# A change to a kernel

A Trainium2 kernel in raw Bass. Each change is traced through the code before it is run; then its result is given, and at the end why.

## The inputs

The reference program's inputs, by name, type and shape:

~~~text
x: float32 [16, 256, 256]
ctx_1024: float32 [16, 256, 256]
mask_BxS2_if1: int32 [16, 256]
L0_attn_w_gate: float32 [512, 256]
L0_attn_w_down: float32 [256, 512]
L0_attn_w_a: float32 [256, 256]
L0_attn_w_i: float32 [256, 256]
L0_attn_w_v: float32 [256, 256]
L0_attn_decay_bias: float32 [256]
L0_attn_g_pre: float32 [256]
L0_attn_g_post: float32 [256]
L0_xattn_Wq: float32 [256, 256]
L0_xattn_bq: float32 [256]
L0_xattn_Wk: float32 [256, 256]
L0_xattn_bk: float32 [256]
L0_xattn_Wv: float32 [256, 256]
L0_xattn_bv: float32 [256]
L0_xattn_Wo: float32 [256, 256]
L0_xattn_bo: float32 [256]
L0_ffn_k0: bool [512, 1024]
L0_ffn_k1: bool [1024, 1024]
L0_ffn_k2: bool [1024, 256]
L0_ffn_s0: float32 []
L0_ffn_s1: float32 []
L0_ffn_s2: float32 []
~~~

## The kernel

This version passes the check below. Parts that the changes do not touch are left out, as marked.

~~~python
from contextlib import ExitStack
import numpy as np
import concourse.bass as bass
from concourse import mybir
F32 = mybir.dt.float32
BF16 = mybir.dt.bfloat16
F16 = mybir.dt.float16
U8 = mybir.dt.uint8
I32 = mybir.dt.int32
ALU = mybir.AluOpType
ACT = mybir.ActivationFunctionType
AX = mybir.AxisListType
RADD = bass.bass_isa.ReduceOp.add
P = 128
NB, S, D = 16, 256, 256
H, DH = 16, 16
F_GATE = 512
F_FFN = 1024
CHUNK = 64
T = 512
G = NB * S // T
NT = T // P
CT = D // P
SEQS = T // S
HG = 4
NHG = H // HG
VW = 32
PARTS_Q = (0, 0, 1, 0, 2, 1)
PARTS_K = (0, 1, 0, 2, 0, 1)
R_MASK = len(PARTS_Q) * DH
R_MAX = R_MASK + 1
K_SCORE = R_MASK + 1
K_SHIFTED = R_MASK + 3
ROUND = 12582912.0
NEG = -3.3895313892515355e38
U_SCALE = 1e10
W1_SCALE = 1.0 / 16.0
A_ITEMS = (
# ... lines 39 to 52 left out
B_ITEMS = (
# ... lines 54 to 59 left out
C_ITEMS = (
# ... lines 61 to 64 left out
ORDER = """
# ... lines 66 to 75 left out
TAIL = 2
def interleave(*stages):
    upcoming = [next(s, None) for s in stages]
    for step in ORDER:
        for i, s in enumerate(stages):
            if upcoming[i] == step:
                upcoming[i] = next(s, None)
    assert upcoming == [None] * len(stages), upcoming
class Count:
    def __init__(self, sem, per, primed=False):
        self.sem, self.per, self.base = sem, per, int(primed)
    def at(self, g, k):
        assert self.base + k > 0
        return self.sem, g * self.per + (self.base + k)
class Ring:
    def __init__(self, items, slots, full, free):
        assert len(items) % slots == 0
        self.where, n_full, n_free = {}, [0] * slots, [0] * slots
        self.readers = {(name, k): readers for name, k, readers in items}
        for n, (name, k, readers) in enumerate(items):
            s = n % slots
            self.where[(name, k)] = (s, n_full[s], n_free[s])
            n_full[s] += 1
            n_free[s] += readers
        self.full = [Count(x, n) for x, n in zip(full, n_full)]
        self.free = [Count(x, n, primed=True) for x, n in zip(free, n_free)]
    def slot(self, name, k=0):
        return self.where[(name, k)][0]
    def full_sem(self, name, k=0):
        return self.full[self.slot(name, k)].sem
    def free_sem(self, name, k=0):
        return self.free[self.slot(name, k)].sem
    def empty(self, g, name, k=0):
        s, _, freed = self.where[(name, k)]
        return self.free[s].at(g, freed)
    def filled(self, g, name, k=0):
        s, filled, _ = self.where[(name, k)]
        return self.full[s].at(g, filled + 1)
    def read(self, g, name, k=0):
        s, _, freed = self.where[(name, k)]
        return self.free[s].at(g, freed + self.readers[(name, k)])
def build(nc, A, out):
    with ExitStack() as ctx:
        def sb(name, shape, dt):
            return ctx.enter_context(nc.sbuf_tensor(name, shape, dt))
        def sem(name):
            return ctx.enter_context(nc.semaphore(name))
        def count(name, per, primed=False):
            return Count(sem(name), per, primed)
        bankA = ctx.enter_context(nc.psum_tensor("bankA", [P, 512], F32))
        bankV = ctx.enter_context(nc.psum_tensor("bankV", [P, 512], F32))
        slotB = [ctx.enter_context(nc.psum_tensor(f"slotB{i}", [P, 1024], F32)) for i in range(2)]
        slotC = [ctx.enter_context(nc.psum_tensor(f"slotC{i}", [P, 512], F32)) for i in range(2)]
# ... lines 129 to 131 left out
        w_kv = sb("w_kv", [P, CT, 2 * D], F32)
        w_q = sb("w_q", [P, CT, D], F32)
        w_o = sb("w_o", [P, CT, D], F32)
        w_0 = sb("w_0", [P, CT, F_FFN], F16)
        w_1 = sb("w_1", [P, F_FFN // P, F_FFN], F16)
        w_2 = sb("w_2", [P, F_FFN // P, D], F16)
        ident = sb("ident", [P, P], F32)
        rows = sb("rows", [P, 6, D], F32)
        g_pre, g_post, bk, bq, bv, bo = (rows[:, i, :] for i in range(6))
        rope = sb("rope", [P, 2, 2, DH], F32)
        dbias = sb("dbias", [P, CT], F32)
        svec = sb("svec", [P, 3], F32)
        cst = sb("cst", [P, 8], F32)
        neg_round, one1 = cst[:, 0:1], cst[:, 1:2]
        half4 = sb("half4", [P, NT], F32)
        one4 = sb("one4", [P, NT], F32)
        wstat = sb("wstat", [P, 8, 5], F32)
        wsk = wstat[:, 6, :]
        fsc = sb("fsc", [P, 12], F32)
        x = sb("x", [P, NT, D], F32)
        x2r = x
        xg = sb("xg", [P, NT, D], F32)
        iv = sb("iv", [P, NT, D], F32)
        ya = sb("ya", [P, NT, D], F32)
        av = sb("av", [P, CT, T], F32)
        sq = sb("sq", [P, CT, T], F32)
        rec = sb("rec", [P, CT, T], F32)
        sg = sb("sg", [P, NT, F_GATE], F32)
        u = sg[:, 0:2, :]
        restart = sb("restart", [P, CT, T], F32)
        xqT = sb("xqT", [P, CT, T], BF16)
        sqT = rec[:, :, :].rearrange("p c t -> p (c t)").bitcast(BF16).rearrange("p (k t) -> p k t", t=T)
        x1 = sb("x1", [P, NT, D], F32)
        xb = x1
        x1T = iv[:, :, :].rearrange("p n d -> p (n d)").rearrange("p (c t) -> p c t", t=T)
        cT = sb("cT", [P, CT, T], F32)
        kb, kt1, kt2 = (b[:, :, :].rearrange("p c t -> p (c t)").rearrange("p (n d) -> p n d", n=NT)
                        for b in (av, sq, rec))
        qb, qt1, qt2 = ya, iv, xg
        part01 = sg[:, 2:4, :].rearrange("p n f -> p (n f)").bitcast(BF16)\
            .rearrange("p (i c t) -> p i c t", i=2, t=T)
        part = [part01[:, 0], part01[:, 1], xqT]
        rest = sg[:, 0:2, :]
        v_aug = sb("v_aug", [P, NT, H, VW], F32)
        q_st = sb("q_st", [P, H, T], BF16)
        k_st = sb("k_st", [P, H, T], BF16)
        st = sb("st", [P, 24, NT], F32)
        bn = sb("bn", [P, NT, 6], F32)
        mv = sb("mv", [P, NT, 2], F32)
        rstd = sb("rstd", [P, NT], F32)
        idle = sb("idle", [P, 66], F32)
        prime = sb("prime", [1, 16], F32)
        junk = sb("junk", [P, D], BF16)
        nmax = sb("nmax", [P, P], F32)
        m_hi = sb("m_hi", [NT * H, P], BF16)
        m_lo = sb("m_lo", [NT * H, P], BF16)
        pr = [sb(f"pr{i}", [P, 2, HG, S], F32) for i in range(2)]
        oS = sb("oS", [P, NHG, T], F32)
        rden = sb("rden", [P, NT, H], F32)
        oN = sb("oN", [P, NT, D], F32)
        oT = oS[:, 0:CT, :]
        x2 = sb("x2", [P, NT, D], F32)
        bn2 = sb("bn2", [P, NT, 6], F32)
        mv2 = sb("mv2", [P, NT, 2], F32)
        rstd2 = sb("rstd2", [P, NT], F32)
        xh = sb("xh", [P, CT, T], F16)
        xl = sb("xl", [P, CT, T], F16)
        h0h = sb("h0h", [P, F_FFN // P, T], F16)
        h0l = sb("h0l", [P, F_FFN // P, T], F16)
        h1h = sb("h1h", [P, F_FFN // P, T], F16)
        h1l = sb("h1l", [P, F_FFN // P, T], F16)
        y = x2
        bn3 = sb("bn3", [P, NT, 6], F32)
        mv3 = sb("mv3", [P, NT, 2], F32)
        rstd3 = sb("rstd3", [P, NT], F32)
        w5 = q_st[:, :, :].rearrange("p h t -> p (h t)").bitcast(F32)[:, 0:3 * CT * D + 2 * CT * F_GATE]
        SPLIT5 = [0, CT * D, 2 * CT * D, 3 * CT * D, 3 * CT * D + CT * F_GATE, 3 * CT * D + 2 * CT * F_GATE]
        k8 = k_st[:, :, :].rearrange("p h t -> p (h t)").bitcast(U8)
        n0, n1, n2 = 2 * CT * F_FFN, (F_FFN // P) * F_FFN, (F_FFN // P) * D
        k0_8 = k8[:, 0:n0].rearrange("p (k n) -> p k n", n=F_FFN)
        k1_8 = k8[:, n0:n0 + n1].rearrange("p (k n) -> p k n", n=F_FFN)
        k2_8 = k8[:, n0 + n1:n0 + n1 + n2].rearrange("p (k n) -> p k n", n=D)
        mask_s = oS[0:NB, 0, 0:S].bitcast(I32)
        mneg = oS[0:NB, 1, 0:S // 2].bitcast(BF16)
        scr = nc.dram_tensor("scr", [2, 3, D, T], BF16).ap()
        mscr = nc.dram_tensor("mscr", [NB * S], BF16).ap()
        wt_in = sem("wt_in")
        w_in = sem("w_in")
        prep = sem("prep")
        prep_sum = sem("prep_sum")
        consts = sem("consts")
        m_out = sem("m_out")
        ready = sem("ready")
        ringA = Ring(A_ITEMS, 1, [sem("a_full")], [sem("a_free")])
        ringB = Ring(B_ITEMS, 2, [sem("b_full0"), sem("b_full1")], [sem("b_free0"), sem("b_free1")])
        ringC = Ring(C_ITEMS, 2, [sem("c_full0"), sem("c_full1")], [sem("c_free0"), sem("c_free1")])
        x_in = count("x_in", 16)
        c_in = count("c_in", 16)
        ssq1 = count("ssq1", NT, primed=True)
        mx1 = count("mx1", 1)
        sc1 = count("sc1", 1)
        q1 = count("q1", NT)
        ig_s = count("ig_s", NT)
        sq_s = count("sq_s", 1)
        rec_s = count("rec_s", CT * SEQS)
        ssq2 = count("ssq2", NT, primed=True)
        mx2 = count("mx2", 1)
        sc2 = count("sc2", 1)
        q2 = count("q2", NT)
        mx3 = count("mx3", 1)
        sc3 = count("sc3", 1)
        q3 = count("q3", NT)
        mv_s = count("mv_s", 1)
        rstd_s = count("rstd_s", 1)
        x1_s = count("x1_s", NT, primed=True)
        xb_s = count("xb_s", 1)
        kb_s = count("kb_s", NT, primed=True)
        kr_s = count("kr_s", 1)
        qr_s = count("qr_s", 1)
        hi_s = count("hi_s", 2 * CT)
        ml_s = count("ml_s", 2, primed=True)
        parts_out = count("parts_out", 2 * 3 * 16, primed=True)
        st_in = count("st_in", (len(PARTS_Q) + len(PARTS_K) + 1) * 16)
        pv_done = count("pv_done", SEQS * NHG, primed=True)
        pv_free = count("pv_free", SEQS * NHG, primed=True)
        mhi_s = count("mhi_s", 1)
        max_in = count("max_in", 2 * NT * 16, primed=True)
        mv2_s = count("mv2_s", 1)
        rstd2_s = count("rstd2_s", 1)
        x2_s = count("x2_s", NT)
        xh_s = count("xh_s", 1)
        h0h_s = count("h0h_s", F_FFN // P)
        h1h_s = count("h1h_s", F_FFN // P)
        mv3_s = count("mv3_s", 1)
        rstd3_s = count("rstd3_s", 1)
        y_s = count("y_s", NT)
        out_s = count("out_s", 16, primed=True)
        dA = sem("dA")
        dB = sem("dB")
        dC = sem("dC")
        aA = sem("aA")
        pA = sem("pA")
        pB = sem("pB")
        pC = sem("pC")
        N_WIN = 11 * 16
        primed = ringA.free + ringB.free + ringC.free + [
            ssq1, ssq2, ml_s, parts_out, pv_done, pv_free, max_in, out_s, x1_s, kb_s]
        x_v = A["x"].rearrange("(n p) d -> p n d", p=P)
        cT_v = A["ctxT"].rearrange("(c p) t -> p c t", p=P)
        out_v = out.rearrange("(n p) d -> p n d", p=P)
        block = ctx.enter_context(nc.Block())
        @block.sync
        def _(sp):
            def load(dst, src, arrived=None):
                sp.dma_start(dst, src).then_inc(arrived or w_in, 16)
            for i, name in enumerate(("waT", "wiT", "wvT")):
                load(w5[:, SPLIT5[i]:SPLIT5[i + 1]].rearrange("p (k n) -> p k n", n=D),
                     A[name].rearrange("(k p) n -> p k n", p=P), wt_in)
            load(w5[:, SPLIT5[3]:SPLIT5[4]].rearrange("p (k n) -> p k n", n=F_GATE),
                 A["wgT"].rearrange("(k p) n -> p k n", p=P), wt_in)
            load(w5[:, SPLIT5[4]:SPLIT5[5]].rearrange("p (k n) -> p k n", n=D),
                 A["wdT"].rearrange("(k p) n -> p k n", p=P), wt_in)
            load(mask_s, A["mask"])
            load(svec[:, :], A["svec"])
            load(k0_8, A["k0"].rearrange("(k p) n -> p k n", p=P))
            load(k1_8, A["k1"].rearrange("(k p) n -> p k n", p=P))
            load(k2_8, A["k2"].rearrange("(k p) n -> p k n", p=P))
            load(rows[:, :, :], A["rows"])
            load(rope[:, :, :, :], A["rope"])
            load(dbias[:, :], A["dbias"])
            load(w_kv[:, :, :], A["wkvT"].rearrange("(k p) n -> p k n", p=P))
            load(w_q[:, :, :], A["wqT"].rearrange("(k p) n -> p k n", p=P))
            load(w_o[:, :, :], A["woT"].rearrange("(k p) n -> p k n", p=P))
            def snap(v):
                return v if isinstance(v, int) else sp.snap(v)
            def load_x(g):
                tile, token = snap(g * NT), snap(g * T)
                x_free, c_free = (snap(g * c.per + 1) for c in (x1_s, kb_s))
                sp.wait_ge(x1_s.sem, x_free)
                sp.dma_start(x[:, :, :], x_v[:, bass.ds(tile, NT), :]).then_inc(x_in.sem, 16)
                sp.wait_ge(kb_s.sem, c_free)
                sp.dma_start(cT[:, :, :], cT_v[:, :, bass.ds(token, T)]).then_inc(c_in.sem, 16)
            def stack(g, n):
                if n == 0:
                    sp.wait_ge(*pv_done.at(g, 0))
                sp.wait_ge(*ml_s.at(g, n + 1))
                for i in range(3):
                    sp.dma_start(scr[n, i].rearrange("(c p) t -> p c t", p=P), part[i][:, :, :])\
                        .then_inc(parts_out.sem, 16)
                if n == 0:
                    sp.dma_start(k_st[R_MASK:R_MASK + 1, :, :],
                                 mscr[bass.ds(g * T, T)].rearrange("(o t) -> o t", o=1)
                                 .unsqueeze(1).broadcast_to([1, H, T])).then_inc(st_in.sem, 16)
                sp.wait_ge(*parts_out.at(g, 3 * 16 * (n + 1)))
                dst, which = ((k_st, PARTS_K), (q_st, PARTS_Q))[n]
                for s, i in enumerate(which):
                    sp.dma_start(dst[DH * s:DH * (s + 1), :, :],
                                 scr[n, i].rearrange("(h d) t -> d h t", d=DH)).then_inc(st_in.sem, 16)
            def max_rows(g):
                sp.wait_ge(*ringB.read(g, "maxT"))
                for r, m in ((R_MAX, m_hi), (R_MAX + 1, m_lo)):
                    for n in range(NT):
                        sp.dma_start(q_st[r:r + 1, :, n * P:(n + 1) * P], m[n * H:(n + 1) * H, :])\
                          .then_inc(max_in.sem, 16)
            def store(g):
                tile, full = snap(g * NT), snap(g * y_s.per + NT)
                sp.wait_ge(y_s.sem, full)
                sp.dma_start(out_v[:, bass.ds(tile, NT), :], y[:, :, :]).then_inc(out_s.sem, 16)
            load_x(0)
            sp.wait_ge(ready, 2)
            sp.dma_start(mscr.rearrange("(b s) -> b s", s=S), mneg).then_inc(m_out, 16)
            sp.wait_ge(m_out, 16)
            load_x(1)
            stack(0, 0)
            stack(0, 1)
            max_rows(0)
            load_x(2)
            stack(1, 0)
            stack(1, 1)
            with sp.Fori(1, G - 2) as g:
                max_rows(g)
                store(g - 1)
                load_x(g + 2)
                stack(g + 1, 0)
                stack(g + 1, 1)
            max_rows(G - 2)
            store(G - 3)
            stack(G - 1, 0)
            stack(G - 1, 1)
            max_rows(G - 1)
            store(G - 2)
            store(G - 1)
            sp.wait_ge(out_s.sem, G * 16 + 1)
        @block.gpsimd
        def _(pool):
            pool.memset(ident[:, :], 0.0).then_inc(consts, 1)
            pool.memset(cst[:, 0:1], -ROUND)
            pool.memset(cst[:, 1:2], 1.0)
            pool.memset(half4[:, :], -0.5)
            pool.memset(one4[:, :], -1.0)
            pool.memset(restart[:, :, :], 0.0)
            pool.memset(nmax[:, :], 0.0)
            pool.memset(idle[:, :], 0.0)
            pool.memset(v_aug[:, :, :, :], 1.0)
            for i, c in enumerate(primed):
                pool.memset(prime[:, i:i + 1], 0.0).then_inc(c.sem, 1)
            pool.wait_ge(consts, 1)
            pool.affine_select(out=ident[:, :], in_=ident[:, :], compare_op=ALU.not_equal, fill=1.0,
                               base=0, pattern=[[-1, P]], channel_multiplier=1).then_inc(consts, 1)
            pool.wait_ge(prep, 5)
            pool.partition_all_reduce(wstat[:, 1, :], wstat[:, 0, :], P, RADD).then_inc(prep_sum, 1)
            pool.wait_ge(prep, 17)
            pool.partition_all_reduce(wstat[:, 4, :], wstat[:, 3, :], P, RADD).then_inc(prep_sum, 1)
            pool.wait_ge(w_in, N_WIN)
            def spare():
                spares[0] = spares[0] % 64 + 1
                pool.tensor_tensor(idle[:, spares[0]:spares[0] + 1], idle[:, 0:1], idle[:, 0:1], ALU.add)
            spares = [0]
            N_PA, N_PB, N_PC = 15, 2, 2
            k = {"A": 0, "B": 0, "C": 0}
            def link(g, stage, ins):
                s, n = {"A": (pA, N_PA), "B": (pB, N_PB), "C": (pC, N_PC)}[stage]
                ins.then_inc(s, 1)
                k[stage] += 1
                pool.wait_ge(s, g * n + k[stage])
                spare()
            def inv_root(g, stage, dst, src, scale, eps):
                link(g, stage, pool.tensor_scalar(dst, src, scale, eps, ALU.mult, ALU.add))
                link(g, stage, pool.tensor_tensor(dst, dst, half4[:, :], ALU.pow))
            def factors(g, ssq, mx, base, scales):
                n, xs, rc, c = (st[:, base + i, :] for i in range(4))
                if ssq is None:
                    link(g, "A", pool.tensor_scalar(xs, mx, 1e-5, None, ALU.max))
                else:
                    inv_root(g, "A", n, ssq, 1.0 / D, 1e-6)
                    link(g, "A", pool.tensor_tensor(xs, n, mx, ALU.mult))
                    link(g, "A", pool.tensor_scalar(xs, xs, 1e-5, None, ALU.max))
                for i, j in enumerate(scales):
                    pool.tensor_scalar(st[:, base + 4 + i, :], xs, wsk[:, j:j + 1], None, ALU.mult)
                link(g, "A", pool.tensor_tensor(rc, xs, one4[:, :], ALU.pow))
                if ssq is not None:
                    link(g, "A", pool.tensor_tensor(rc, rc, n, ALU.mult))
                return pool.tensor_scalar(c, rc, 127.0, None, ALU.mult)
            def a_stats1(g):
                pool.wait_ge(*ssq1.at(g, NT))
                spare()
                pool.wait_ge(*mx1.at(g, 1))
                spare()
                factors(g, st[:, 0, :], st[:, 1, :], 2, (0, 1, 2)).then_inc(sc1.sem, 1)
            def a_stats2(g):
                pool.wait_ge(*ssq2.at(g, NT))
                spare()
                pool.wait_ge(*mx2.at(g, 1))
                spare()
                factors(g, st[:, 9, :], st[:, 10, :], 11, (3,)).then_inc(sc2.sem, 1)
            def a_stats3(g):
                pool.wait_ge(*mx3.at(g, 1))
                spare()
                factors(g, None, st[:, 16, :], 17, (4,)).then_inc(sc3.sem, 1)
            def a_norm(g):
                pool.wait_ge(*mv_s.at(g, 1))
                spare()
                link(g, "A", pool.tensor_scalar(rstd[:, :], mv[:, :, 1], 1.0, 1e-5, ALU.mult, ALU.add))
                pool.tensor_tensor(rstd[:, :], rstd[:, :], half4[:, :], ALU.pow).then_inc(rstd_s.sem, 1)
            def a_bias(g):
                pool.wait_ge(*ringA.filled(g, "x1T", CT - 1))
                spare()
                pool.tensor_tensor(xb[:, :, :], x1[:, :, :],
                                   bo.unsqueeze(1).broadcast_to([P, NT, D]), ALU.add).then_inc(xb_s.sem, 1)
            def b_norm(g):
                pool.wait_ge(*mv2_s.at(g, 1))
                spare()
                link(g, "B", pool.tensor_scalar(rstd2[:, :], mv2[:, :, 1], 1.0, 1e-5, ALU.mult, ALU.add))
                link(g, "B", pool.tensor_tensor(rstd2[:, :], rstd2[:, :], half4[:, :], ALU.pow))
                pool.tensor_copy(rstd2[:, :], rstd2[:, :]).then_inc(rstd2_s.sem, 1)
            def c_norm(g):
                pool.wait_ge(*mv3_s.at(g, 1))
                spare()
                link(g, "C", pool.tensor_scalar(rstd3[:, :], mv3[:, :, 1], 1.0, 1e-5, ALU.mult, ALU.add))
                link(g, "C", pool.tensor_tensor(rstd3[:, :], rstd3[:, :], half4[:, :], ALU.pow))
                pool.tensor_copy(rstd3[:, :], rstd3[:, :]).then_inc(rstd3_s.sem, 1)
# ... lines 453 to 465 left out
            def stages_bc(g):
                yield "bn2"
                k["B"] = 0
                b_norm(g)
                assert k["B"] == N_PB, k
            def tail(g):
                yield "bn3"
                k["C"] = 0
                c_norm(g)
                assert k["C"] == N_PC, k
            interleave(stage_a(0))
            interleave(stage_a(1), stages_bc(0))
            with pool.Fori(1, G - 1) as g:
                interleave(stage_a(g + 1), stages_bc(g), tail(g - 1))
            interleave(stages_bc(G - 1), tail(G - 2))
            interleave(tail(G - 1))
        @block.scalar
        def _(act):
            N_AA = 1
            k = {"A": 0}
            act.wait_ge(w_in, N_WIN)
            act.wait_ge(consts, 2)
            def link(g, ins):
                ins.then_inc(aA, 1)
                k["A"] += 1
                act.wait_ge(aA, g * N_AA + k["A"])
            def a_squares1(g):
                act.wait_ge(*x_in.at(g, 16))
                for n in range(NT):
                    act.wait_ge(*ssq1.at(g, n))
                    act.activation(junk[:, :], x[:, n, :], ACT.Square, accum_out=st[:, 0, n:n + 1])\
                       .then_inc(ssq1.sem, 1)
            def a_unround(g, name, c, dst):
                act.wait_ge(*ringA.filled(g, name, c))
                act.activation(dst, bankA[:, :], ACT.Identity, bias=neg_round).then_inc(ringA.free_sem(name, c), 1)
            def a_gates(g):
                for n in range(NT):
                    yield f"iv{n}"
                    if n == 0:
                        act.wait_ge(*sc1.at(g, 1))
                    act.wait_ge(*ringA.filled(g, "iv", n))
                    act.activation(iv[:, n, :], bankA[:, 0:D], ACT.Sigmoid, scale=st[:, 7, n:n + 1])\
                       .then_inc(ig_s.sem, 1)
                    if n % 2:
                        yield f"a{n // 2}"
                        act.wait_ge(*ringA.filled(g, "a", n // 2))
                        for m in (n - 1, n):
                            ins = act.activation(ya[:, m, :], bankA[:, D * (m % 2):D * (m % 2) + D],
                                                 ACT.Copy, scale=st[:, 6, m:m + 1])
                        ins.then_inc(ringA.free_sem("a", n // 2), 1)
            def a_decay(g):
                for c in range(CT):
                    yield f"aT{c}"
                    act.wait_ge(*ringA.filled(g, "aT", c))
                    ins = act.activation(av[:, c, :], bankA[:, :], ACT.Sigmoid, bias=dbias[:, c:c + 1])
                    ins.then_inc(ringA.free_sem("aT", c), 1)
                yield "sq"
                act.wait_ge(*ringA.read(g, "aT", CT - 1))
                link(g, act.activation(sq[:, :, :], av[:, :, :], ACT.Square))
                act.activation(sq[:, :, :], sq[:, :, :], ACT.Sqrt, scale=-1.0, bias=one1).then_inc(sq_s.sem, 1)
            def a_squares2(g):
                for p in range(2):
                    yield f"rec{p}"
                    act.wait_ge(*ringA.filled(g, "rec", p))
                    for e in range(2):
                        n = 2 * p + e
                        act.wait_ge(*ssq2.at(g, n))
                        ins = act.activation(junk[:, :], bankA[:, D * e:D * e + D], ACT.Square,
                                             accum_out=st[:, 9, n:n + 1])
                        ins.then_inc(ssq2.sem, 1)
            def a_silu(g):
                for n in range(NT):
                    yield f"gate{n}"
                    if n == 0:
                        act.wait_ge(*sc2.at(g, 1))
                    act.wait_ge(*ringA.filled(g, "gate", n))
                    ins = act.activation(sg[:, n, :], bankA[:, :], ACT.Silu, scale=st[:, 15, n:n + 1])
                    ins.then_inc(ringA.free_sem("gate", n), 1)
            def a_x1T(g):
                for c in range(CT):
                    yield f"x1T{c}"
                    act.wait_ge(*ringA.filled(g, "x1T", c))
                    act.activation(x1T[:, c, :], bankA[:, :], ACT.Copy).then_inc(ringA.free_sem("x1T", c), 1)
            def a_first_part(g, n):
                for c in range(CT):
                    yield f"{('krT', 'qrT')[n]}{c}"
                    if c == 0:
                        act.wait_ge(*parts_out.at(g, 3 * 16 * n))
                    act.wait_ge(*ringA.filled(g, ("krT", "qrT")[n], c))
                    act.activation(part[0][:, c, :], bankA[:, :], ACT.Copy).then_inc(hi_s.sem, 1)
            def b_max_rows(g):
                act.wait_ge(*max_in.at(g, 0))
                act.wait_ge(*ringB.filled(g, "maxT"))
                act.activation(m_hi[:, :], slotB[ringB.slot("maxT")][0:NT * H, 0:P], ACT.Copy)\
                   .then_inc(mhi_s.sem, 1)
            def b_exp(g):
                for i in range(SEQS * NHG):
                    yield f"exp{i}"
                    act.wait_ge(*pv_done.at(g, max(i - 1, 0)))
                    for c in range(2):
                        act.wait_ge(*ringB.filled(g, "shifted", 2 * i + c))
                        ins = act.activation(pr[i % 2][:, c, :, :].rearrange("p h s -> p (h s)"),
                                             slotB[ringB.slot("shifted", 2 * i + c)][:, :], ACT.Exp,
                                             scale=DH ** -0.5)
                        ins.then_inc(ringB.free_sem("shifted", 2 * i + c), 1)
                    if i >= 1:
                        b_values(g, i - 1)
                yield "values"
                b_values(g, SEQS * NHG - 1)
            def b_values(g, i):
                act.wait_ge(*pv_done.at(g, i + 1))
                b, hg = divmod(i, NHG)
                act.activation(oS[:, hg, b * S:(b + 1) * S], bankV[:, 0:S], ACT.Copy).then_inc(pv_free.sem, 1)
            def b_oT(g):
                act.wait_ge(*ringB.filled(g, "oT"))
                act.activation(oT[:, :, :].rearrange("p c t -> p (c t)"),
                                             slotB[ringB.slot("oT")][:, :], ACT.Copy).then_inc(ringB.free_sem("oT"), 1)
            def b_xh(g):
                act.wait_ge(*ringB.filled(g, "x2T"))
                act.activation(xh[:, :, :].rearrange("p c t -> p (c t)"),
                               slotB[ringB.slot("x2T")][:, :], ACT.Copy).then_inc(xh_s.sem, 1)
            def c_first_part(g, name, m, dst, done):
                act.wait_ge(*ringC.filled(g, name, m))
                act.activation(dst[:, m, :], slotC[ringC.slot(name, m)][:, :], ACT.Relu).then_inc(done.sem, 1)
            def stage_a(g):
                yield "scale"
                k["A"] = 0
                a_squares1(g)
                for c in range(CT):
                    yield f"xqT{c}"
                    if c == 0:
                        act.wait_ge(*parts_out.at(g, 0))
                    a_unround(g, "xqT", c, xqT[:, c, :])
                yield from a_gates(g)
                yield from a_decay(g)
                yield from a_squares2(g)
                for c in range(CT):
                    yield f"rqT{c}"
                    a_unround(g, "rqT", c, xqT[:, c, :])
                yield from a_silu(g)
                for c in range(F_GATE // P):
                    yield f"sqT{c}"
                    a_unround(g, "sqT", c, sqT[:, c, :])
                yield from a_x1T(g)
                yield from a_first_part(g, 0)
                yield from a_first_part(g, 1)
                assert k["A"] == N_AA, k
            def stages_bc(g):
                yield "max"
                b_max_rows(g)
                yield from b_exp(g)
                yield "oT"
                b_oT(g)
                yield "x2T"
                b_xh(g)
                for m in range(F_FFN // P):
                    yield f"l0_{m}"
                    c_first_part(g, "l0", m, h0h, h0h_s)
                for m in range(TAIL):
                    yield f"l1_{m}"
                    c_first_part(g, "l1", m, h1h, h1h_s)
            def tail(g):
                for m in range(TAIL, F_FFN // P):
                    yield f"l1_{m}.3"
                    c_first_part(g, "l1", m, h1h, h1h_s)
            interleave(stage_a(0))
            interleave(stage_a(1), stages_bc(0))
            with act.Fori(1, G - 1) as g:
                interleave(stage_a(g + 1), stages_bc(g), tail(g - 1))
            interleave(stages_bc(G - 1), tail(G - 2))
            interleave(tail(G - 1))
        @block.tensor
        def _(pe):
# ... lines 639 to 641 left out
            def a_transpose(g, name, c, src):
                pe.wait_ge(*ringA.empty(g, name, c))
                for n in range(NT):
                    ins = pe.transpose(bankA[:, n * P:(n + 1) * P], src[:, n, c * P:(c + 1) * P], ident[:, :])
                ins.then_inc(ringA.full_sem(name, c), 1)
            def a_project(g, name, k, out_cols, w, cols, xT, tiles):
                pe.wait_ge(*ringA.empty(g, name, k))
                kt = xT.shape[1]
                for i, n in enumerate(tiles):
                    for c in range(kt):
                        ins = pe.matmul(bankA[:, i * out_cols:(i + 1) * out_cols],
                                        xT[:, c, n * P:(n + 1) * P], w[:, c, cols[0]:cols[1]],
                                        start=c == 0, stop=c == kt - 1)
                ins.then_inc(ringA.full_sem(name, k), 1)
# ... lines 656 to 677 left out
            def a_recurrence(g):
                for p in range(2):
                    yield f"rec{p}"
                    if p == 0:
                        pe.wait_ge(*rec_s.at(g, CT * SEQS))
                    pe.wait_ge(*ringA.empty(g, "rec", p))
                    for e in range(2):
                        for c in range(CT):
                            n = 2 * p + e
                            ins = pe.transpose(bankA[:, e * D + c * P:e * D + (c + 1) * P],
                                               rec[:, c, n * P:(n + 1) * P], ident[:, :])
                    ins.then_inc(ringA.full_sem("rec", p), 1)
# ... lines 690 to 736 left out
            def b_scores(g):
                for n in range(NT):
                    b = n // 2
                    for hg in range(NHG):
                        un = n * NHG + hg
                        yield f"score{un}"
                        if un == 0:
                            pe.wait_ge(*st_in.at(g, st_in.per))
                        pe.wait_ge(*ringB.empty(g, "score", un))
                        dst = slotB[ringB.slot("score", un)]
                        for j in range(HG):
                            h = hg * HG + j
                            ins = pe.matmul(dst[:, j * S:(j + 1) * S], q_st[0:K_SCORE, h, n * P:(n + 1) * P],
                                            k_st[0:K_SCORE, h, b * S:(b + 1) * S], start=True, stop=True)
                        ins.then_inc(ringB.full_sem("score", un), 1)
            def b_max_transpose(g):
                for un in (NT * NHG - 2, NT * NHG - 1):
                    pe.wait_ge(*ringB.read(g, "score", un))
                pe.wait_ge(*ringB.empty(g, "maxT"))
                ins = pe.transpose(slotB[ringB.slot("maxT")][:, 0:P], nmax[:, :], ident[:, :])
                ins.then_inc(ringB.full_sem("maxT"), 1)
            def b_shifted(g, i):
                b, hg = divmod(i, NHG)
                for c in range(2):
                    pe.wait_ge(*ringB.empty(g, "shifted", 2 * i + c))
                    dst = slotB[ringB.slot("shifted", 2 * i + c)]
                    n = 2 * b + c
                    for j in range(HG):
                        h = hg * HG + j
                        ins = pe.matmul(dst[:, j * S:(j + 1) * S], k_st[0:K_SHIFTED, h, n * P:(n + 1) * P],
                                        q_st[0:K_SHIFTED, h, b * S:(b + 1) * S], start=True, stop=True)
                    ins.then_inc(ringB.full_sem("shifted", 2 * i + c), 1)
            def b_weighted(g, i):
                b, hg = divmod(i, NHG)
                pe.wait_ge(*pv_free.at(g, i))
                for c in range(2):
                    pe.wait_ge(*ringB.read(g, "shifted", 2 * i + c))
                    for j in range(HG):
                        ins = pe.matmul(bankV[j * VW:(j + 1) * VW, 0:S], v_aug[:, 2 * b + c, hg * HG + j, :],
                                        pr[i % 2][:, c, j, :], start=c == 0, stop=c == 1,
                                        tile_position=(0, j * VW))
                ins.then_inc(pv_done.sem, 1)
            def b_attend(g):
                for i in range(SEQS * NHG):
                    yield f"exp{i}"
                    if i == 0:
                        pe.wait_ge(*max_in.at(g, max_in.per))
                    b_shifted(g, i)
                    if i >= 1:
                        b_weighted(g, i - 1)
                yield "values"
                b_weighted(g, SEQS * NHG - 1)
# ... lines 789 to 826 left out
            def c_layer(g, name, m, w, parts, kt, quarters=1):
                dst = slotC[ringC.slot(name, m)]
                for i, (a, c) in enumerate((a, c) for c in range(kt) for a in parts):
                    if i % (2 * kt // quarters) == 0:
                        yield f"{name}_{m}" + (f".{i * quarters // (2 * kt)}" if quarters > 1 else "")
                    if i == 0:
                        pe.wait_ge(*ringC.empty(g, name, m))
                    ins = pe.matmul(dst[:, :], w[:, c, m * P:(m + 1) * P], a[:, c, :],
                                    start=i == 0, stop=i == 2 * kt - 1)
                ins.then_inc(ringC.full_sem(name, m), 1)
# ... lines 837 to 865 left out
            def tail(g):
                for m in range(TAIL, F_FFN // P):
                    yield from c_layer(g, "l1", m, w_1, (h0h, h0l), F_FFN // P, quarters=4)
                for p in range(2):
                    yield from c_last_layer(g, p)
            def stage_a(g):
                yield from a_quantized(g)
                yield from a_recurrence(g)
                yield from a_network(g)
                yield from a_qkv(g)
            def stages_bc(g):
                yield from b_scores(g)
                yield "max"
                b_max_transpose(g)
                yield from b_attend(g)
                yield from b_project(g)
                yield from c_all(g)
# ... lines 883 to 890 left out
        def _(dve):
            steps = [0]
            def prepared(ins):
                steps[0] += 1
                ins.then_inc(prep, 1)
            def settle(ins=None):
                if ins is not None:
                    prepared(ins)
                dve.wait_ge(prep, steps[0])
# ... lines 900 to 911 left out
            for i in range(5):
                prepared(dve.tensor_reduce(wstat[:, 3, i:i + 1], w5s[i], AX.X, ALU.add,
                                           apply_absolute_value=True))
            assert steps[0] == 17
            dve.wait_ge(prep_sum, 2)
# ... lines 917 to 934 left out
            N = {"A": 15, "B": 8, "C": 4}
            chain = {"A": dA, "B": dB, "C": dC}
            k = {"A": 0, "B": 0, "C": 0}
            def mark(stage, ins):
                ins.then_inc(chain[stage], 1)
                k[stage] += 1
            def link(g, stage, ins=None):
                if ins is not None:
                    mark(stage, ins)
                dve.wait_ge(chain[stage], g * N[stage] + k[stage])
            def bank2(b):
                return b[:, :].rearrange("p (n d) -> p n d", d=D)
            def over_tokens(row, n):
                return row.unsqueeze(1).broadcast_to([P, n, D])
            def a_scale(g):
                dve.wait_ge(*x_in.at(g, 16))
                link(g, "A", dve.tensor_tensor(xg[:, :, :], x[:, :, :], over_tokens(g_pre, NT), ALU.mult))
                dve.tensor_reduce(st[:, 1, :], xg[:, :, :], AX.X, ALU.max, apply_absolute_value=True)\
                   .then_inc(mx1.sem, 1)
            def a_round(g, src, factor, ready_, done):
                dve.wait_ge(*ready_.at(g, 1))
                for n in range(NT):
                    dve.tensor_scalar(src[:, n, :], src[:, n, :], st[:, factor, n:n + 1], ROUND,
                                      ALU.mult, ALU.add).then_inc(done.sem, 1)
            def a_gated_value(g):
                for n in range(NT):
                    yield f"iv{n}"
                    dve.wait_ge(*ig_s.at(g, n + 1))
                    ins = dve.scalar_tensor_tensor(iv[:, n, :], bankA[:, D:2 * D], st[:, 8, n:n + 1],
                                                   iv[:, n, :], ALU.mult, ALU.mult)
                    ins.then_inc(ringA.free_sem("iv", n), 1)
# ... lines 966 to 978 left out
                                               ALU.mult))
                link(g, "A", dve.tensor_tensor_scan(u.rearrange(flat), av[:, :, :].rearrange(flat),
                                                    restart[:, :, :].rearrange(flat), 0.0, ALU.mult, ALU.max))
                dve.wait_ge(*ringA.read(g, "ivT", CT - 1))
                link(g, "A", dve.scalar_tensor_tensor(u, u, 1.0, sq[:, :, :], ALU.min, ALU.mult))
                yield "recur"
                for c in range(CT):
                    for b in range(SEQS):
                        t = slice(b * S, (b + 1) * S)
                        dve.tensor_tensor_scan(rec[:, c, t], av[:, c, t], u[:, c, t], 0.0, ALU.mult, ALU.add)\
                           .then_inc(rec_s.sem, 1)
            def a_residual(g):
                for p in range(2):
                    yield f"rec{p}"
                    n = slice(2 * p, 2 * p + 2)
                    dve.wait_ge(*ssq2.at(g, 2 * p + 2))
                    mark("A", dve.tensor_tensor(xg[:, n, :], bank2(bankA), over_tokens(g_post, 2), ALU.mult))
                    ins = dve.scalar_tensor_tensor(x2r[:, n, :], x[:, n, :], 2.0, bank2(bankA),
                                                   ALU.mult, ALU.add)
                    ins.then_inc(ringA.free_sem("rec", p), 1)
                link(g, "A")
                dve.wait_ge(*ringA.read(g, "rec", 1))
                dve.tensor_reduce(st[:, 10, :], xg[:, :, :], AX.X, ALU.max, apply_absolute_value=True)\
                   .then_inc(mx2.sem, 1)
            def a_gate_max(g):
                for n in range(NT):
                    yield f"gate{n}"
                    dve.wait_ge(*ringA.read(g, "gate", n))
                    ins = dve.tensor_reduce(st[:, 16, n:n + 1], sg[:, n, :], AX.X, ALU.max,
                                            apply_absolute_value=True)
                ins.then_inc(mx3.sem, 1)
            def normalize(g, stage, src, bn_, mv_, done, rstd_, ready_, dst, out_sem, last):
                for n in range(NT):
                    mark(stage, dve.bn_stats(bn_[:, n, :], src[:, n, :]))
                link(g, stage)
                dve.memset(idle[:, 65:66], 0.0)
                for n in range(NT):
                    ins = dve.bn_aggr(mv_[:, n, :], bn_[:, n, :])
                ins.then_inc(done.sem, 1)
                yield last
                dve.wait_ge(*done.at(g, 1))
                dve.wait_ge(*ready_.at(g, 1))
                for n in range(NT):
                    dve.tensor_scalar(dst[:, n, :], src[:, n, :], mv_[:, n, 0:1], rstd_[:, n:n + 1],
                                      ALU.subtract, ALU.mult).then_inc(out_sem.sem, 1)
            def a_down(g):
                for p in range(2):
                    yield f"down{p}"
                    dve.wait_ge(*ringA.filled(g, "down", p))
                    for e in range(2):
                        n = 2 * p + e
                        ins = dve.scalar_tensor_tensor(x2r[:, n, :], bankA[:, e * D:(e + 1) * D],
                                                       st[:, 21, n:n + 1], x2r[:, n, :], ALU.mult, ALU.add)
                    ins.then_inc(ringA.free_sem("down", p), 1)
            def rotate(g, b, t1, t2):
                for n in range(NT):
                    cos = rope[:, 0, n % 2, :].unsqueeze(1).broadcast_to([P, H, DH])
                    bh = b[:, n, :].rearrange("p (h d) -> p h d", d=DH)
                    dve.tensor_tensor(t1[:, n, :].rearrange("p (h d) -> p h d", d=DH), bh, cos, ALU.mult)
                    for e in range(2):
                        sin = rope[:, 1, n % 2, e::2].unsqueeze(1).broadcast_to([P, H, DH // 2])
                        o = t2[:, n, :].rearrange("p (h d) -> p h d", d=DH)
                        ins = dve.tensor_tensor(o[:, :, e::2], bh[:, :, 1 - e::2], sin, ALU.mult)
                link(g, "A", ins)
                return dve.tensor_tensor(t1[:, :, :], t1[:, :, :], t2[:, :, :], ALU.add)
            def a_kv(g, n):
                dve.wait_ge(*ringA.filled(g, "kv", n))
                dve.tensor_tensor(kb[:, n, :], bankA[:, 0:D], bk, ALU.add).then_inc(kb_s.sem, 1)
                ins = dve.tensor_tensor(v_aug[:, n, :, 0:DH],
                                        bankA[:, D:2 * D].rearrange("p (h d) -> p h d", d=DH),
                                        bv.rearrange("p (h d) -> p h d", d=DH), ALU.add)
                ins.then_inc(ringA.free_sem("kv", n), 1)
            def a_q(g, p):
                dve.wait_ge(*ringA.filled(g, "q", p))
                ins = dve.tensor_tensor(qb[:, 2 * p:2 * p + 2, :], bank2(bankA), over_tokens(bq, 2), ALU.add)
                ins.then_inc(ringA.free_sem("q", p), 1)
            def a_parts(g, i, c):
                if c == 0 and i:
                    dve.wait_ge(*ml_s.at(g, 1))
                dve.wait_ge(*hi_s.at(g, CT * i + c + 1))
                ins = dve.tensor_tensor(rest[:, c, :], bankA[:, :], part[0][:, c, :], ALU.subtract)
                ins.then_inc(ringA.free_sem(("krT", "qrT")[i], c), 1)
                if c == CT - 1:
                    if i:
                        dve.wait_ge(*parts_out.at(g, 3 * 16))
                    dve.wait_ge(*ringA.read(g, ("krT", "qrT")[i], CT - 1))
                    link(g, "A", dve.tensor_scalar(part[1][:, :, :], rest[:, :, :], 1.0, None, ALU.mult))
                    dve.tensor_tensor(part[2][:, :, :], rest[:, :, :], part[1][:, :, :], ALU.subtract)\
                       .then_inc(ml_s.sem, 1)
            def a_kv_qk(g):
                norm = normalize(g, "A", x2r, bn, mv, mv_s, rstd, rstd_s, x1, x1_s, "x1")
                yield "bn"
                dve.wait_ge(*ringA.read(g, "down", 1))
                last = next(norm)
                for n in range(NT):
                    yield f"kv{n}"
                    a_kv(g, n)
                yield last
                for _ in norm:
                    pass
                yield "rotk"
                dve.wait_ge(*kb_s.at(g, NT))
                rotate(g, kb, kt1, kt2).then_inc(kr_s.sem, 1)
                for p in range(2):
                    yield f"q{p}"
                    a_q(g, p)
                for c in range(CT):
                    yield f"krT{c}"
                    a_parts(g, 0, c)
                yield "rotq"
                dve.wait_ge(*ringA.read(g, "q", 1))
                rotate(g, qb, qt1, qt2).then_inc(qr_s.sem, 1)
                for c in range(CT):
                    yield f"qrT{c}"
                    a_parts(g, 1, c)
            def b_max(g):
                for n in range(NT):
                    for hg in range(NHG):
                        un = n * NHG + hg
                        yield f"score{un}"
                        dve.wait_ge(*ringB.filled(g, "score", un))
                        ins = dve.tensor_reduce(
                            nmax[:, n * H + hg * HG:n * H + (hg + 1) * HG],
                            slotB[ringB.slot("score", un)][:, :].rearrange("p (h s) -> p h s", s=S),
                            AX.X, ALU.max, negate=True)
                        ins.then_inc(ringB.free_sem("score", un), 1)
            def b_max_low(g):
                yield "max"
                dve.wait_ge(*mhi_s.at(g, 1))
                ins = dve.tensor_tensor(m_lo[:, :], slotB[ringB.slot("maxT")][0:NT * H, 0:P], m_hi[:, :],
                                        ALU.subtract)
                ins.then_inc(ringB.free_sem("maxT"), 1)
            def b_divide(g):
                for n in range(NT):
                    yield f"oTok{n}"
                    dve.wait_ge(*ringB.filled(g, "oTok", n))
                    o = slotB[ringB.slot("oTok", n)][:, 0:H * VW].rearrange("p (h w) -> p h w", w=VW)
                    link(g, "B", dve.reciprocal(rden[:, n, :], o[:, :, DH]))
                    ins = dve.tensor_tensor(oN[:, n, :].rearrange("p (h d) -> p h d", d=DH), o[:, :, 0:DH],
                                            rden[:, n, :].unsqueeze(2).broadcast_to([P, H, DH]), ALU.mult)
                    ins.then_inc(ringB.free_sem("oTok", n), 1)
            def b_out(g):
                yield "wo"
                dve.wait_ge(*ringB.filled(g, "wo"))
                dve.wait_ge(*out_s.at(g, 0))
                dve.wait_ge(*xb_s.at(g, 1))
                ins = dve.tensor_tensor(x2[:, :, :].rearrange("p n d -> p (n d)"),
                                        slotB[ringB.slot("wo")][:, :],
                                        xb[:, :, :].rearrange("p n d -> p (n d)"), ALU.add)
                ins.then_inc(ringB.free_sem("wo"), 1)
                yield "bn2"
                dve.wait_ge(*ringB.read(g, "wo"))
                yield from normalize(g, "B", x2, bn2, mv2, mv2_s, rstd2, rstd2_s, x2, x2_s, "x2")
                yield "x2T"
                dve.wait_ge(*xh_s.at(g, 1))
                ins = dve.tensor_tensor(xl[:, :, :].rearrange("p c t -> p (c t)"),
                                        slotB[ringB.slot("x2T")][:, :],
                                        xh[:, :, :].rearrange("p c t -> p (c t)"), ALU.subtract)
                ins.then_inc(ringB.free_sem("x2T"), 1)
            def c_second_part(g, name, m, hi, lo, done):
                dve.wait_ge(*done.at(g, m + 1))
                ins = dve.scalar_tensor_tensor(lo[:, m, :], slotC[ringC.slot(name, m)][:, :], 0.0,
                                               hi[:, m, :], ALU.max, ALU.subtract)
                ins.then_inc(ringC.free_sem(name, m), 1)
            def c_out(g):
                for p in range(2):
                    yield f"l2_{p}.3"
                    dve.wait_ge(*ringC.filled(g, "l2", p))
                    ins = dve.scalar_tensor_tensor(y[:, 2 * p:2 * p + 2, :], bank2(slotC[ringC.slot("l2", p)]),
                                                   fsc[:, 5:6], x2[:, 2 * p:2 * p + 2, :], ALU.mult, ALU.add)
                    ins.then_inc(ringC.free_sem("l2", p), 1)
                yield "bn3"
                for p in range(2):
                    dve.wait_ge(*ringC.read(g, "l2", p))
                yield from normalize(g, "C", y, bn3, mv3, mv3_s, rstd3, rstd3_s, y, y_s, "y")
# ... lines 1154 to 1209 left out
            def tail(g):
                k["C"] = 0
                for m in range(TAIL, F_FFN // P):
                    yield f"l1_{m}.3"
                    c_second_part(g, "l1", m, h1h, h1l, h1h_s)
                yield from c_out(g)
                assert k["C"] == N["C"], k
# ... lines 1217 to 1222 left out
def _rope_table():
    inv = (1.0 / 10000.0 ** (np.arange(0, DH, 2, dtype=np.float32) / DH)).astype(np.float32)
    f = np.arange(S, dtype=np.float32)[:, None] * inv[None, :]
    emb = np.concatenate([f, f], axis=-1)
    sign = np.where(np.arange(DH) % 2 == 0, -1.0, 1.0).astype(np.float32)
    t = np.stack([np.cos(emb), np.sin(emb) * sign]).astype(np.float32)
    return np.ascontiguousarray(t.reshape(2, 2, P, DH).transpose(2, 0, 1, 3))
def kernel(**inputs):
    import concourse.bacc as bacc
    from concourse.bass_utils import run_bass_kernel_spmd
    a = {n: np.asarray(v) for n, v in inputs.items()}
    def bcast(v):
        return np.broadcast_to(v, (P,) + v.shape)
# ... lines 1236 to 1253 left out
    aps = {n: nc.dram_tensor("in_" + n, v.shape, mybir.dt.from_np(v.dtype), kind="ExternalInput").ap()
           for n, v in arrays.items()}
    out = nc.dram_tensor("out", (NB * S, D), F32, kind="ExternalOutput").ap()
# ... lines 1257 to 1260 left out
~~~

## The check

Each version is built for the chip and then run in the instruction-level simulator with its race detector on. The run must end, and the outputs must be finite and agree with the reference within bounds. A version can fail by a data race, a semaphore race, a deadlock, NaN or inf, wrong values, a read of memory that it has not written, or a refusal by the build. The simulator fills memory that was never written with NaN and refuses most reads of bytes that still belong to an earlier tile. The race detector takes semaphore waits and drains, with what follows from them, as order. Queue order serves between TensorE's matmuls and transposes, except in the row-tile case below; on another engine it does not order a compute instruction's write after an earlier compute instruction's read, whatever the distance. It also counts as data races, when nothing orders them, two engines on one PSUM bank and 32-partition quadrant, reads included; two matmuls from different row tiles of one tiling mode into one bank and quadrant; and two Pool instructions in which different Q7 cores both read or both write the same 16 partitions, the cores being counted from each operand's start partition. A wait on an engine's compute instruction covers its earlier compute instructions. Most reads of SBUF or PSUM bytes last written under another tensor's name are refused, padding included.

## Change 1, to the kernel above

~~~diff
--- before.py
+++ after.py
@@ -213,7 +213,7 @@
         k2_8 = k8[:, n0 + n1:n0 + n1 + n2].rearrange("p (k n) -> p k n", n=D)
         mask_s = oS[0:NB, 0, 0:S].bitcast(I32)
         mneg = oS[0:NB, 1, 0:S // 2].bitcast(BF16)
-        scr = nc.dram_tensor("scr", [2, 3, D, T], BF16).ap()
+        scr = nc.dram_tensor("scr", [2, 3, DH, H, T], BF16).ap()
         mscr = nc.dram_tensor("mscr", [NB * S], BF16).ap()
         wt_in = sem("wt_in")
         w_in = sem("w_in")
@@ -316,8 +316,8 @@
                     sp.wait_ge(*pv_done.at(g, 0))
                 sp.wait_ge(*ml_s.at(g, n + 1))
                 for i in range(3):
-                    sp.dma_start(scr[n, i].rearrange("(c p) t -> p c t", p=P), part[i][:, :, :])\
-                        .then_inc(parts_out.sem, 16)
+                    sp.dma_start(scr[n, i].rearrange("d (c h) t -> h d c t", c=CT),
+                                 part[i][:, :, :].rearrange("(h d) c t -> h d c t", d=DH)).then_inc(parts_out.sem, 16)
                 if n == 0:
                     sp.dma_start(k_st[R_MASK:R_MASK + 1, :, :],
                                  mscr[bass.ds(g * T, T)].rearrange("(o t) -> o t", o=1)
@@ -326,7 +326,7 @@
                 dst, which = ((k_st, PARTS_K), (q_st, PARTS_Q))[n]
                 for s, i in enumerate(which):
                     sp.dma_start(dst[DH * s:DH * (s + 1), :, :],
-                                 scr[n, i].rearrange("(h d) t -> d h t", d=DH)).then_inc(st_in.sem, 16)
+                                 scr[n, i]).then_inc(st_in.sem, 16)
             def max_rows(g):
                 sp.wait_ge(*ringB.read(g, "maxT"))
                 for r, m in ((R_MAX, m_hi), (R_MAX + 1, m_lo)):
~~~

### Trace

1. The diff, hunk by hunk.
   - `scr` becomes `[2, 3, DH, H, T]` = [2,3,16,16,512] instead of [2,3,256,512]. This is DRAM, with the same 131072 elements per (n, i).
   - The `stack` store still takes `part[i]` to `scr[n, i]`. Both sides are now 4-D views of shape [8, 16, 2, 512], and the increment is 16 on `parts_out`.
   - The `stack` load reads `scr[n, i]` directly, [16,16,512], into `dst[DH * s:DH * (s + 1), :, :]`, with 16 on `st_in`.

2. Is the new DRAM layout the right permutation? The old channel was c*128+p, and the old load split the channel into (h d) with d = 16. With p = 16*h' + d, the head is 8*c + h'. The new view `"d (c h) t -> h d c t"` with c=2 gives h = 8 and sends (h', d, c, t) to [d, 8c+h', t].
   - Partition 0, c=0 goes to d=0, head 0.
   - Partition 37 (h'=2, d=5), c=1 goes to d=5, head 10. The old channel was 165 = 10*16+5, so they agree.
   - Partition 127, c=1 goes to d=15, head 15.
   
   As arithmetic on indices, the permutation is right and each DRAM element is named once.

3. Do the counts still hold? Each store gives 16. For n=0, three stores give 48, and `parts_out.at(g, 3 * 16 * (n + 1))` waits for base 1 + 48 at g=0. For n=1 it waits for 97. At g=1 the period is 96, so the waits are 145 and 193. The loads give 12*16 and the mask row 16, which matches `st_in` per = 13*16. Each load still follows the wait on the full count, so store to load through DRAM is ordered.

4. Is `scr` reuse across n or g ordered? The index n separates K from Q. For the next g, `ml_s.at(g, n + 1)` must be met. Upstream, `a_scores` consumers wait `st_in.at(g, st_in.per)`; the SP stream reaches `max_rows(g)` through `ringB.read(g, "maxT")`, which follows the scores and therefore the completed loads. For g=0 to g=1, `max_rows(0)` stands before `stack(1, 0)`. (The waiting function is `b_scores`, not `a_scores`.) The next store therefore follows the old loads.

5. Is the load legal? The destination starts at partition 16*s, with 16 partitions outermost. The source rows are contiguous runs of 16*512 elements. Shapes match at [16,16,512], and rows 0..95 of k_st and q_st are written as before. Nothing is wrong on this side.

6. Is the store's SBUF operand legal? `part[i][:, :, :].rearrange("(h d) c t -> h d c t", d=DH)` splits the partition axis. Dim 0 steps 16 partitions, count 8; dim 1 steps one whole partition, count 16; then c and t. The Trainium skill's page on DMA states that an SBUF-side pattern whose non-leading dim steps whole partitions builds and runs but mis-addresses: the partition is taken from dim 0 only, and later steps are applied inside that partition's row.

7. Where does that land for g=0, n=0, i=0? `sg` has rows of 4*512*4 = 8192 bytes. `part01` starts 4096 bytes into the row, and part[0] covers 2048 bytes. For h'=0, d=0 the read is right. For d=1 it stays in partition 0, 8192 bytes further, at sg+12288. `sg` ends at sg+8192. In declaration order `restart` takes 4096 bytes, so, if placed in that order, the read lands on `xqT`, which ACT and DVE wrote under that name. For d=15 it lies 122880 bytes past part[0]. Whatever the placement, d≥1 is outside `sg`'s row, in other tensors' bytes.

8. Could the two dims fold back? On the SBUF side alone, 16 rows × 8 and 1 row × 16 fold to 128 partitions. On the DRAM side h steps 512 and d steps 8192, so those two do not fold into one step. Only a builder that folds each side by itself would restore a 128-partition dim 0, and no printed line shows that. The skill does not say either.

9. What follows downstream? Only partitions 0, 16, …, 112 would be taken, and 15 of 16 channel groups would come from foreign bytes. A read under another tensor's name is refused at the first such store, before scores are formed. Values would also be wrong, but later. These reads could also race with writers of the neighbouring tensors.

10. Weighing: semaphores, permutation and load hold. The store's partition-stepping second dim is the one fault, certain under the stated addressing, met at `stack(0, 0)`, i=0. The forecast is a refused read of another tensor's data. The main doubt is whether the split partition axis is folded or followed flat, in which case the version would pass.

Verdict before the run: it reads memory that it has not written, or goes out of bounds (chance of passing: 36 in 100).

### Result

The version was refused by the build.

~~~text
AssertionError: Cannot rearrange SBTensorHandle or PSumTensorHandle across different partitions
  line 1257, in kernel: build(nc, aps, out)
  line 283, in build: @block.sync
  line 345, in _: stack(0, 0)
  line 320, in stack: part[i][:, :, :].rearrange("(h d) c t -> h d c t", d=DH)).then_inc(parts_out.sem, 16)
~~~

## Trying a fix

Step 6 found the fault: in `stack(0, 0)` the message refuses `part[i][:, :, :].rearrange("(h d) c t -> h d c t", d=DH)`, which splits 128 partitions into 8 by 16. Eight sliced stores per part keep the new layout; `parts_out` must then count 24 stores per `n`.

~~~diff
--- before.py
+++ after.py
@@ -251,5 +251,5 @@
         hi_s = count("hi_s", 2 * CT)
         ml_s = count("ml_s", 2, primed=True)
-        parts_out = count("parts_out", 2 * 3 * 16, primed=True)
+        parts_out = count("parts_out", 2 * 24 * 16, primed=True)
         st_in = count("st_in", (len(PARTS_Q) + len(PARTS_K) + 1) * 16)
         pv_done = count("pv_done", SEQS * NHG, primed=True)
@@ -317,11 +317,12 @@
                 sp.wait_ge(*ml_s.at(g, n + 1))
                 for i in range(3):
-                    sp.dma_start(scr[n, i].rearrange("d (c h) t -> h d c t", c=CT),
-                                 part[i][:, :, :].rearrange("(h d) c t -> h d c t", d=DH)).then_inc(parts_out.sem, 16)
+                    for h in range(H // CT):
+                        sp.dma_start(scr[n, i].rearrange("d (c h) t -> h d c t", c=CT)[h],
+                                     part[i][DH * h:DH * (h + 1), :, :]).then_inc(parts_out.sem, 16)
                 if n == 0:
                     sp.dma_start(k_st[R_MASK:R_MASK + 1, :, :],
                                  mscr[bass.ds(g * T, T)].rearrange("(o t) -> o t", o=1)
                                  .unsqueeze(1).broadcast_to([1, H, T])).then_inc(st_in.sem, 16)
-                sp.wait_ge(*parts_out.at(g, 3 * 16 * (n + 1)))
+                sp.wait_ge(*parts_out.at(g, 24 * 16 * (n + 1)))
                 dst, which = ((k_st, PARTS_K), (q_st, PARTS_Q))[n]
                 for s, i in enumerate(which):
@@ -551,5 +552,5 @@
                     yield f"{('krT', 'qrT')[n]}{c}"
                     if c == 0:
-                        act.wait_ge(*parts_out.at(g, 3 * 16 * n))
+                        act.wait_ge(*parts_out.at(g, 24 * 16 * n))
                     act.wait_ge(*ringA.filled(g, ("krT", "qrT")[n], c))
                     act.activation(part[0][:, c, :], bankA[:, :], ACT.Copy).then_inc(hi_s.sem, 1)
@@ -1061,5 +1062,5 @@
                 if c == CT - 1:
                     if i:
-                        dve.wait_ge(*parts_out.at(g, 3 * 16))
+                        dve.wait_ge(*parts_out.at(g, 24 * 16))
                     dve.wait_ge(*ringA.read(g, ("krT", "qrT")[i], CT - 1))
                     link(g, "A", dve.tensor_scalar(part[1][:, :, :], rest[:, :, :], 1.0, None, ALU.mult))
~~~

Each store now takes a plain slice of 16 partitions, [16, 2, 512] on both sides, and the eight values of `h` cover all heads once. The period becomes 768, with waits at 385 and 769 for g=0; the printed waits of SP, ACT and DVE follow. The SP wait for each full batch still orders the next batch's increments. The risk is a left-out wait on `parts_out` with the old middle count, or a limit on the count, which ends at 6145. Chance of passing: 85 in 100.

The patched version passed the check.

The pass confirms that plain slices build and that counts of 384 and 768 hold in the simulator; the patched version was not run on a chip. It cures the fault and keeps the `DH`-major `scr` with its unsplit loads. It gives up three 128-partition stores per `n` for 24 of 16 partitions. "Step 6 found the fault" holds for the operand and dim only: that step expected "builds and runs".

## Why change 1 failed

The deciding rule comes from the message: on an SBUF or PSUM tensor, `rearrange` may not break up the partition dim. That fits the Trainium skill's SBUF page, by which a compute engine takes an operand's partitions from dim 0 alone and which refers to the DMA page for the queues' form of the rule.

Before the change, the store passed `part[i][:, :, :]` whole, and the splits `"(c p) t -> p c t"` and `"(h d) t -> d h t"` stood on the DRAM side, where no partition dim exists.

On a chip. The build refuses this version, so no program exists and nothing reaches a chip.

The trace in hindsight. Step 6 found the right operand and the right dim. It then took from the skill's DMA page that such a pattern "builds and runs but mis-addresses", and step 10 forecast a refused read of foreign bytes. Neither asked whether `rearrange` on an SBUF tensor accepts the split. The page speaks of an access pattern that reaches the DMA; this one was refused by `rearrange` before its DMA existed. For the same reason step 1 is false where it calls both sides 4-D views: the view on the SBUF side could not be made.

The printed code gave a hint. Every other `rearrange` of an SBUF or PSUM view whose pattern is printed, such as `"p c t -> p (c t)"`, leaves p alone, while `"(c p) t -> p c t"` is applied only to DRAM. That pointed to the build as the place of failure without proving it.

Steps 7 and 9, on where the bytes would land, therefore describe a program that was never built. The folding doubt in step 8 does not arise either. The permutation of step 2 holds on recount, and the patched version keeps it. The counts of step 3 hold for three stores per `n`; the patched version replaces its 48 by 384.

To carry over. When a change rearranges an SBUF or PSUM tensor of raw Bass (an `SBTensorHandle` or `PSumTensorHandle`, as the message puts it), check first that the pattern does not break up the partition dim, which the builder's `rearrange` refuses there, before working out which bytes it would address. A split of the partition axis that moves from the DRAM side of a DMA to the SBUF side is one such case.
